# A change to a kernel

A Trainium2 kernel in raw Bass. Each change is traced through the code before it is run; then its result is given, and at the end why.

## The inputs

From the reference program:

~~~python
kernel_name = 'mk_perceiver_d1_seqx_r8_d2a0ea'
~~~

The reference program's inputs, by name, type and shape:

~~~text
x: float32 [128, 32, 128]
ctx_768: float32 [128, 257, 96]
L0_xattn_Wq: float32 [128, 1024]
L0_xattn_Wk: float32 [96, 1024]
L0_xattn_Wv: float32 [96, 1024]
L0_xattn_Wo: float32 [1024, 128]
L0_xattn_bo: float32 [128]
L0_attn_mix_k: float32 [1, 1, 128]
L0_attn_mix_v: float32 [1, 1, 128]
L0_attn_mix_r: float32 [1, 1, 128]
L0_attn_W_key: float32 [128, 128]
L0_attn_W_value: float32 [128, 128]
L0_attn_W_receptance: float32 [128, 128]
L0_attn_W_output: float32 [128, 128]
L0_attn_time_decay: float32 [16]
L0_attn_time_first: float32 [16]
L0_ffn_Wr: float32 [8, 128]
L0_ffn_br: float32 [8]
L0_ffn_W1: float32 [8, 512, 128]
L0_ffn_b1: float32 [8, 512]
L0_ffn_W2: float32 [8, 128, 512]
L0_ffn_b2: float32 [8, 128]
~~~

## The kernel

This version passes the check below. Parts that the changes do not touch are left out, as marked.

~~~python
from contextlib import ExitStack
import concourse.bass as bass
from concourse import mybir
ALU = mybir.AluOpType
ACT = mybir.ActivationFunctionType
AX = mybir.AxisListType
F32 = mybir.dt.float32
F16 = mybir.dt.float16
I32 = mybir.dt.int32
U32 = mybir.dt.uint32
P = 128
EPS = 1e-5
FMAX = 3.4028234663852886e38
def wait(eng, sem, value):
    if isinstance(value, int) and value <= 0:
        return
    eng.wait_ge(sem, value)
# ... lines 18 to 29 left out
def perceiver_layer_kernel(nc, x, ctx, ctxT, WqT, WkT, WvT, Wo, bo, mixT, W4T, WrT, br, W1T, b1T_d, W2T, b2, out):
    B, N, C = x.shape
    _, M, CC = ctx.shape
    HD = WqT.shape[0]
    H = 16
    D = HD // H
    SCALE = float(D) ** -0.5
    TOK = B * N
    G = TOK // P
    GB = P // N
    QT = H * N // P
    Q = H * N
    MC = M // P
    LAST = M - 1
    assert M == MC * P + 1 and Q == 512
    NP2 = 2
# ... lines 46 to 52 left out
    HS = C // H
    R3 = 3
    MG = 2
    MS = MG * GB
    MT = MG * P
    MCH = G // MG
    LR = R3 * QT
# ... lines 60 to 65 left out
    top = ExitStack()
    def sb(name, shape, dt=F32):
        return top.enter_context(nc.sbuf_tensor(name, shape, dt))
# ... lines 69 to 75 stand in the diff
        one = sb("one", [P, 1])
        ident = sb("ident", [P, P], F16)
        stats = sb("stats", [P, G, 6])
# ... lines 79 to 105 left out
        er = sb("er", [P, MT])
        er1 = sb("er1", [P, MT])
        esum = sb("esum", [P, MT])
        ekv = sb("ekv", [P, MT])
        fab = sb("fab", [P, 2, MT])
        cs = sb("cs", [P, 2, MS, N + 1])
# ... lines 112 to 154 left out
        s_ctx = [sem(f"s_ctx{i}") for i in range(NP2)]
# ... lines 156 to 160 left out
        s_ctxT = [sem(f"s_ctxT{i}") for i in range(NP2)]
        s_cTh = sem("s_cTh")
        s_z = [sem(f"s_z{i}") for i in range(NP2)]
# ... lines 164 to 167 left out
        s_S = sem("s_S")
        s_nmax = sem("s_nmax")
        s_exp = sem("s_exp")
# ... lines 171 to 173 left out
        s_elo = sem("s_elo")
        s_left = sem("s_left")
        s_L12 = sem("s_L12")
        s_T = sem("s_T")
        s_Th = sem("s_Th")
        s_Tl = sem("s_Tl")
# ... lines 180 to 183 left out
        s_res = sem("s_res")
# ... lines 185 to 188 left out
        s_m = {n: sem("m_" + n) for n in ("w", "zero", "stat", "mv", "rs", "rs2", "xd", "xn", "xT", "xc", "k", "v", "r", "ek", "er", "er1", "sum",
# ... lines 190 to 211 left out
        def asb(name, shape, dt=F32):
            return arena.enter_context(nc.sbuf_tensor(name, shape, dt))
# ... lines 214 to 221 left out
        NC8 = NP2 * GB
        chi = asb("chi", [P, NC8, MC, CC], F16)
        clo = asb("clo", [P, NC8, MC, CC], F16)
# ... lines 225 to 233 left out
        nmax = asb("nmax", [P, NP2, QT])
# ... lines 235 to 238 left out
        e12p = asb("e12p", [P, NP2, P], F16)
        Th = asb("Th", [P, NP2, MC, Q], F16)
        Tl = asb("Tl", [P, NP2, MC, Q], F16)
        L12 = asb("L12", [P, NP2, P], F16)
# ... lines 243 to 252 left out
        def lsb(name, shape, dt=F32):
            return late.enter_context(nc.sbuf_tensor(name, shape, dt))
        w1r = lsb("w1r", [P, E, FF])
        w2fr = lsb("w2fr", [P, E, FF])
        W1h = lsb("W1h", [P, E, FF], F16)
        W1l = lsb("W1l", [P, E, FF], F16)
        W2h = lsb("W2h", [P, E, FF], F16)
        W2l = lsb("W2l", [P, E, FF], F16)
# ... lines 261 to 265 left out
        tri = lsb("tri", [P, P], F16)
        onesh = lsb("onesh", [P, P], F16)
# ... lines 268 to 275 left out
        hot = lsb("hot", [P, G, E], F16)
# ... lines 277 to 279 left out
        before = lsb("before", [P, G, E])
# ... lines 281 to 294 left out
        xsh = lsb("xsh", [P, 2, P], F16)
        xsl = lsb("xsl", [P, 2, P], F16)
        hr = lsb("hr", [P, 2, FC, P])
        hh = lsb("hh", [P, UN, FC, P], F16)
        hl = lsb("hl", [P, UN, FC, P], F16)
        yb = lsb("yb", [P, UN, C + 1])
# ... lines 301 to 307 stand in the diff
        out_rows = out.rearrange("b n c -> (b n) c")
        sorted_rows = nc.dram_tensor("sorted_rows", [NT * P, RW], F32, kind="Internal").ap()
        ctx_main = ctx[:, 0:MC * P, :].rearrange("b (p s) c -> p b s c", s=MC)
        def heads(buf, k):
            return buf[:, :, :].rearrange("p (q two) c -> p two q c", two=2)[:, k % 2, 4 * (k // 2):4 * (k // 2) + 4, :]
        def where(it, j):
            return 8 * it + j, 2 * it + j // GB, j % GB, (j // GB) % NP2
        def pe_scores(n, par, b, s4, tiles):
            wait(nc.tensor, s_cTh, n + 1)
            wait(nc.tensor, s_cT, n + 1)
            for t in tiles:
                wait(nc.tensor, s_exp, QT * n + 1 if t == 3 else QT * (n - 1) + (t or 3) + 1)
                for k, (w, c) in enumerate(((qh, 0), (qh, 1), (ql, 0))):
                    last = nc.tensor.matmul(bank[SB[t]][:, 0:M], w[:, par, b, t * P:(t + 1) * P],
                                            cT[:, s4, c, 0:M], start=(k == 0), stop=(k == 2))
                last.then_inc(s_S, 1)
        QB = (0, 1, 2, 3)
        def pe_q(k, c, tok, b=3, free=None):
            wait(nc.tensor, s_ql, k if free is None else free)
            for hh in range(QT):
                h = QT * c + hh
                for k, (w, a) in enumerate(((Ahi, x1h), (Ahi, x1l), (Alo, x1h))):
# ... lines 330 to 344 stand in the diff
            for t in range(QT):
                last = nc.tensor.matmul(bank[6][0:CC, t * P:(t + 1) * P], Z[:, gp, b, t, :], L12[:, par, :],
# ... lines 347 to 362 stand in the diff
            last.then_inc(s_T, 1)
        def n_static(n):
            return n if isinstance(n, int) else None
        def exists(n, last=B):
            return not isinstance(n, int) or 0 <= n < last
        def pe_step(it, j):
            n, g, jj, gp = where(it, j)
            if exists(n + 1):
                if (j + 1) % GB == 0:
                    wait(nc.tensor, s_ql, n + 5)
                pe_scores(n + 1, ((j + 1) // GB) % NP2, (j + 1) % GB, (j + 1) % 4, (0, 1, 2))
# ... lines 374 to 393 stand in the diff
            pe_early(n)
            if exists(n):
                pe_probsT(n, n_par(j), 1)
        def chunk(it, back):
            c = it - back
            return c if exists(c, MCH) else None
        UNIT = {4: 1, 6: 2, 8: 3, 10: 4, 12: 5, 14: 6, 20: 7}
        def pe_early(n):
            n = n_static(n)
            if n is not None and -1 <= n < 3:
                k = n + 1
                wait(nc.tensor, s_ql, n + 6)
                wait(nc.tensor, s_wvo, 32)
                for a in range(4):
                    lo, pair = (k % 2) * D, k // 2 * 4 + a
                    last = nc.tensor.matmul(bank[3][0:CC, a * C:(a + 1) * C], wvT[lo:lo + D, pair, :],
                                            wo_r[lo:lo + D, pair, :], start=True, stop=True)
                last.then_inc(s_ab, 1)
            if n in UNIT:
                wait(nc.tensor, s_ql, n + 6)
                wait(nc.tensor, s_xn1, UNIT[n] + 1)
                pe_norm_T(UNIT[n] % 2, 3, s_x1T)
        def act_early(n):
            n = n_static(n)
            if n is not None and -1 <= n < 3:
                k = n + 1
                wait(nc.scalar, s_ab, 5 + k)
                nc.scalar.activation(heads(Bhi, k), bank[3][0:CC, :].rearrange("p (a c) -> p a c", a=4), ACT.Copy)\
                    .then_inc(s_abh, 1)
            if n in UNIT:
                act_x1h(UNIT[n])
# ... lines 425 to 435 left out
        def dve_x1l(u):
            wait(nc.vector, s_x1h, u + 1)
            nc.vector.tensor_tensor(x1l[:, T * u:T * (u + 1)], bank[3][:, :], x1h[:, T * u:T * (u + 1)],
                                    ALU.subtract).then_inc(s_x1l, 1)
        def dve_moments1(groups):
            for k in groups:
                if k % GQ == 0:
                    nc.vector.wait_ge(s_x[k // GQ], 16)
                nc.vector.bn_stats(stats[:, k, :], X[:, k, :]).then_inc(s_ln, 1)
# ... lines 445 to 447 left out
        def dve_norm1(u):
            wait(nc.vector, s_x1T, u - 1)
            wait(nc.vector, s_rst1, u // 2 + 1)
            for t in range(CT):
                k = CT * u + t
                last = nc.vector.tensor_scalar(xn[:, u % 2, t, :], X[:, k, :], mv1[:, k, 0:1], rst1[:, k:k + 1],
# ... lines 454 to 482 left out
        def dve_early_end(n):
            n = n_static(n)
            if n is not None and -1 <= n < 3:
                k = n + 1
                wait(nc.vector, s_abh, 5 + k)
                nc.vector.tensor_tensor(heads(Blo, k), bank[3][0:CC, :].rearrange("p (a c) -> p a c", a=4),
                                        heads(Bhi, k), ALU.subtract).then_inc(s_abl, 1)
# ... lines 490 to 509 left out
        def pool_bo(u):
            wait(nc.gpsimd, s_bob, 16)
            wait(nc.gpsimd, s_xn1, u + 1)
            xc = X[:, CT * u:CT * (u + 1), :]
            nc.gpsimd.tensor_tensor(xc, xc, bob[:, :].unsqueeze(1).broadcast_to([P, CT, C]), ALU.add).then_inc(s_bo, 1)
        def pool_early(n):
# ... lines 516 to 518 left out
            if n in UNIT:
                pool_bo(UNIT[n])
            if n == 3:
                pool_tables()
        def pool_tables():
# ... lines 524 to 529 left out
            nc.gpsimd.affine_select(out=bv, in_=bv, compare_op=ALU.is_ge, fill=0.0, base=0,
                                    pattern=[[-HS, H], [0, HS]], channel_multiplier=1).then_inc(s_tab, 1)
            nc.gpsimd.wait_ge(s_tab, 4)
            nc.gpsimd.affine_select(out=bv, in_=bv, compare_op=ALU.is_ge, fill=0.0, base=HS - 1,
                                    pattern=[[HS, H], [0, HS]], channel_multiplier=-1).then_inc(s_tab, 1)
            nc.gpsimd.memset(xT33[:, :, 0:1], 0.0).then_inc(s_m["zero"], 1)
            nc.gpsimd.memset(cs[:, :, :, 0:1], 0.0).then_inc(s_m["zero"], 1)
        def pe_mix_free(it, j):
            prev = n_static(it)
            prev = None if prev is None else 8 * it + j - 1
            if prev is not None and -1 <= prev < 3:
# ... lines 541 to 560 stand in the diff
            else:
# ... lines 562 to 575 stand in the diff
                if n_static(it) == 2:
                    wait(nc.tensor, s_m["w"], 2)
                    wait(nc.tensor, s_tab, 5)
# ... lines 579 to 582 left out
            if j == 5 and chunk(it, 3) is not None:
                c = it - 3
                pe_mix_bank(it, j, n)
                wait(nc.tensor, s_m["o"], c + 1)
                for t in range(MG):
# ... lines 588 to 604 stand in the diff
                nc.tensor.matmul(bank[3][:, 0:MT], w2T[:, 2, :], xm[:, 1, :], start=True, stop=True).then_inc(s_m["r"], 1)
        def n_par(j):
            return j % NP2
        def act_step(it, j):
            n, g, jj, gp = where(it, j)
            if exists(n - 1):
                wait(nc.scalar, s_PV, n - 2)
                for c in range(MC):
                    wait(nc.scalar, s_T, MC * (n - 1) + c + 1)
                    nc.scalar.activation(Th[:, n_par(j - 1), c, :], bank[4 + c][:, :], ACT.Copy).then_inc(s_Th, 1)
            for t in range(QT):
                if t == 2 and exists(n + 4):
                    if (j + 4) % GB == 0:
                        wait(nc.scalar, s_ctxT[((j + 4) // GB) % NP2],
                             16 * (it + 1 + ((j + 4) // GB - ((j + 4) // GB) % NP2) // NP2))
                    act_cT(n + 4, (j + 4) % 4, ((j + 4) // GB) % NP2, (j + 4) % GB)
# ... lines 621 to 627 stand in the diff
                if t == 2 and exists(n + 5):
                    act_q(n + 5, (gp + 1 + (jj + 1) // GB) % NP2, (j + 1) % GB)
            if exists(n - 1):
# ... lines 631 to 633 left out
                nc.scalar.activation(Oh[:, ((j - 1) // GB) % NP2, :, ((j - 1) % GB) * N:((j - 1) % GB + 1) * N],
                                     bank[6][0:CC, :].rearrange("p (h t) -> p h t", h=H), ACT.Copy).then_inc(s_Oh, 1)
            act_mix(it, j)
            act_early(n)
        def act_cT(n, s4, par, b):
# ... lines 639 to 662 stand in the diff
                nc.scalar.activation(er[:, :], bank[3][:, 0:MT], ACT.Exp, scale=-1.0).then_inc(s_m["er"], 1)
                wait(nc.scalar, s_m["dm"], c)
                wait(nc.scalar, s_m["er"], c + 1)
                nc.scalar.activation(er1[:, :], er[:, :], ACT.Copy, bias=1.0).then_inc(s_m["er1"], 1)
        def q_view(buf, par, c):
            return buf[:, par, :, c * P:(c + 1) * P].rearrange("p b (h t) -> p h b t", h=QT)
        def act_q(k, par, c, b=3):
            wait(nc.scalar, s_q, k + 1)
            wait(nc.scalar, s_S, QT * (k - c) - QT * GB)
            nc.scalar.activation(q_view(qh, par, c), bank[b][0:CC, :].rearrange("p (h b t) -> p h b t", h=QT, b=GB),
                                 ACT.Copy).then_inc(s_qh, 1)
        def dve_q(k, par, c, b=3):
            wait(nc.vector, s_qh, k + 1)
            nc.vector.tensor_tensor(q_view(ql, par, c), bank[b][0:CC, :].rearrange("p (h b t) -> p h b t", h=QT, b=GB),
# ... lines 677 to 690 stand in the diff
            dve_stat(it, j, g, jj, gp)
            dve_mix_a(it, j)
            if jj == 1 and exists(g - 2, G):
                wait(nc.vector, s_m["stat"], g - 1)
            if exists(n + 5):
                dve_q(n + 5, (gp + 1 + (jj + 1) // GB) % NP2, (j + 1) % GB)
            if jj == 1 and exists(g - 2, G):
                nc.vector.bn_aggr(mv[:, gp, :], stats2[:, gp, :]).then_inc(s_m["mv"], 1)
            dve_mix_b(it, j)
            dve_early(n)
            if exists(n + 1):
                wait(nc.vector, s_exp, QT * (n + 2))
                wait(nc.vector, s_pn, n)
                nc.vector.reciprocal(rsum[:, n_par(j + 1), :], sums[:, n_par(j + 1), :]).then_inc(s_rs, 1)
            dve_mix_c(it, j)
# ... lines 706 to 715 stand in the diff
                sl = (slice(None), ((j - 1) // GB) % NP2, slice(None), slice(((j - 1) % GB) * N, ((j - 1) % GB + 1) * N))
                nc.vector.tensor_tensor(Ol[sl], bank[6][0:CC, :].rearrange("p (h t) -> p h t", h=H), Oh[sl],
                                        ALU.subtract).then_inc(s_Ol, 1)
            dve_mix_end(it, j)
# ... lines 720 to 726 stand in the diff
                wait(nc.vector, s_m["res"], it - 2)
        def dve_stat(it, j, g, jj, gp):
            if jj == 1 and exists(g - 2, G):
                nc.vector.bn_stats(stats2[:, gp, :],
                                   X[:, bass.ds(g - 2, 1), :].rearrange("p o c -> p (o c)")).then_inc(s_m["stat"], 1)
            if j == 6 and chunk(it, 3) is not None:
                c = it - 3
                for t in range(MG):
                    nc.vector.bn_stats(stats[:, bass.ds(MG * c + t, 1), :].rearrange("p o s -> p (o s)"),
                                       X[:, bass.ds(MG * c + t, 1), :].rearrange("p o c -> p (o c)")).then_inc(s_m["stat3"], 1)
        def dve_scans(c, k, half):
            wait(nc.vector, s_m["st"], 2 * c - 1 + k)
            wait(nc.vector, s_m["fab"], 2 * c + 1 + k)
            for b in range(half * MS // 2, (half + 1) * MS // 2):
                last = nc.vector.tensor_tensor_scan(cs[:, 1 - k, b, 1:N + 1], onesn[:, :],
                                                    fab[:, 1 - k, b * N:(b + 1) * N], 0.0, ALU.mult, ALU.add)
            last.then_inc(s_m["cs"], 1)
        def dve_state(c, k):
            wait(nc.vector, s_m["sst"], 2 * c)
            wait(nc.vector, s_m["st"], 2 * c + 1 + k)
            nc.vector.tensor_scalar(scl[:, 1 - k, :], sraw[:, 1 - k, :], -FMAX, FMAX, ALU.max, ALU.min)\
                .then_inc(s_m["scl"], 1)
            wait(nc.vector, s_m["scl"], 2 * c + 1 + k)
# ... lines 750 to 760 stand in the diff
                wait(nc.vector, s_m["sst"], 2 * c + 1)
# ... lines 762 to 770 stand in the diff
                nc.vector.scalar_tensor_tensor(num[:, :], ekv[:, :], nlw[:, 1:2], sst[:, 0, :], ALU.mult, ALU.add)\
                    .then_inc(s_m["num"], 1)
                wait(nc.vector, s_m["rec"], c)
                wait(nc.vector, s_m["er1"], c + 1)
                wait(nc.vector, s_m["dn"], c + 1)
# ... lines 776 to 782 stand in the diff
                nc.vector.reciprocal(rec[:, :], denm[:, :]).then_inc(s_m["rec"], 1)
        def dve_mix_end(it, j):
            if j == 5 and chunk(it, 3) is not None:
                c = it - 3
                wait(nc.vector, s_m["y"], c + 1)
# ... lines 788 to 794 stand in the diff
                wait(nc.vector, s_m["ek"], c + 1)
                wait(nc.vector, s_m["v"], c + 1)
                nc.vector.tensor_tensor(ekv[:, :], ek[:, :], bank[3][:, 0:MT], ALU.mult).then_inc(s_m["ekv"], 1)
        def pool_prep(n, s8, par, b):
            wait(nc.gpsimd, s_PV, n - 7)
            nc.gpsimd.tensor_tensor(chi[:, s8, :, :], raw[:, par, b, :, :],
                                    one[:, 0:1].unsqueeze(2).broadcast_to([P, MC, CC]), ALU.mult)\
                .then_inc(s_chi, 1)
            wait(nc.gpsimd, s_chi, n + 1)
            nc.gpsimd.tensor_tensor(clo[:, s8, :, :], raw[:, par, b, :, :], chi[:, s8, :, :], ALU.subtract)\
                .then_inc(s_clo, 1)
        def pool_cT(n, s4, par, b):
            wait(nc.gpsimd, s_cTh, n + 1)
            nc.gpsimd.tensor_tensor(cT[:, s4, 1, 0:M], rawT[:, par, b, :], cT[:, s4, 0, 0:M], ALU.subtract)\
                .then_inc(s_cT, 1)
        def pool_step(it, j):
            n, g, jj, gp = where(it, j)
            if exists(n + 1):
                wait(nc.gpsimd, s_rs, n + 2)
                wait(nc.gpsimd, s_T, MC * n)
                par = n_par(j + 1)
                nc.gpsimd.tensor_tensor(Pn[:, par, :, :], Pe[:, par, :, :],
                                        rsum[:, par, :].unsqueeze(2).broadcast_to([P, QT, M]), ALU.mult)\
                    .then_inc(s_pn, 1)
                wait(nc.gpsimd, s_pn, n + 2)
                wait(nc.gpsimd, s_left, n)
                lastcol = Pn[:, par, :, LAST:M].rearrange("p t o -> p (t o)")
                e12 = e12p[:, par, 0:LR].rearrange("p (r t) -> p r t", t=QT)
                nc.gpsimd.tensor_tensor(e12[:, 0:R3:2, :], lastcol.unsqueeze(1).broadcast_to([P, 2, QT]),
                                        one[:, 0:1].unsqueeze(2).broadcast_to([P, 2, QT]), ALU.mult).then_inc(s_ehi, 1)
                wait(nc.gpsimd, s_ehi, n + 2)
                nc.gpsimd.tensor_tensor(e12[:, 1, :], lastcol, e12[:, 0, :], ALU.subtract).then_inc(s_elo, 1)
            if exists(n + 4):
                if (j + 4) % GB == 0:
                    wait(nc.gpsimd, s_ctx[((j + 4) // GB) % NP2], 16 * (it + 1 + ((j + 4) // GB - ((j + 4) // GB) % NP2) // NP2))
                pool_prep(n + 4, (j + 4) % NC8, ((j + 4) // GB) % NP2, (j + 4) % GB)
                if (j + 4) % GB == 0:
                    wait(nc.gpsimd, s_ctxT[((j + 4) // GB) % NP2],
                         16 * (it + 1 + ((j + 4) // GB - ((j + 4) // GB) % NP2) // NP2))
                pool_cT(n + 4, (j + 4) % 4, ((j + 4) // GB) % NP2, (j + 4) % GB)
            pool_mix(it, j)
            pool_early(n)
        def pool_mix(it, j):
            if j == 5 and chunk(it, 1) is not None:
# ... lines 839 to 855 left out
            if j == 6 and chunk(it, 1) is not None:
                c = it - 1
                nc.gpsimd.tensor_tensor(xd[:, :, :], X[:, bass.ds(MG * c, MG), :],
                                        mv[:, :, 0:1].broadcast_to([P, MG, C]), ALU.subtract).then_inc(s_m["xd"], 1)
                wait(nc.gpsimd, s_m["rs2"], c + 1)
# ... lines 861 to 878 stand in the diff
                wait(nc.gpsimd, s_m["dx"], c + 1)
                nc.gpsimd.tensor_tensor(mdx[:, :, :], dx[:, :].unsqueeze(1).broadcast_to([P, 2, MT]),
                                        mix[:, 1:3].unsqueeze(2).broadcast_to([P, 2, MT]), ALU.mult).then_inc(s_m["mdx"], 1)
                wait(nc.gpsimd, s_m["mdx"], c + 1)
# ... lines 883 to 903 stand in the diff
        def pipeline(eng, step):
            for i in range(4):
# ... lines 906 to 937 left out
        def dve_var(chain):
            chain.mark(nc.vector.tensor_tensor(tmpv[:, :], stats[:, :, 1], stats[:, :, 4], ALU.add))
            chain.mark(nc.vector.tensor_tensor(std[:, :], stats[:, :, 1], stats[:, :, 4], ALU.subtract))
# ... lines 941 to 956 left out
        def dve_norm(i, par, s):
            for t in range(CT):
                k = CT * i + t
                last = nc.vector.tensor_scalar(xn[:, par, t, :], X[:, bass.ds(k, 1), :].rearrange("p o c -> p (o c)"),
                                               mean[:, bass.ds(k, 1)],
                                               rst[:, bass.ds(k, 1)], ALU.subtract, ALU.mult)
# ... lines 963 to 968 left out
        def _(sp):
            GX = G // NQ
            def load_x(i):
                sp.dma_start(X[:, GX * i:GX * (i + 1), :], xt_dram[:, GX * i:GX * (i + 1), :]).then_inc(s_x[i], 16)
            def load_ctx(g, par):
                b0 = GB * g
                wait(sp, s_clo, GB * (g - 1))
                wait(sp, s_cT, GB * (g - 1))
                sp.dma_start(rawT[:, par, :, :], ctxT[bass.ds(b0, GB), :, :].rearrange("b c m -> c b m"))\
                    .then_inc(s_ctxT[par], 16)
                sp.dma_start(raw[:, par, :, 0:MC, :], ctx_main[:, bass.ds(b0, GB), :, :]).then_inc(s_ctx[par], 16)
            def load_z(g, par):
                wait(sp, s_PV, GB * (g - 1))
                for t in range(QT):
                    sp.dma_start(Z[t:LR:QT, par, :, t, :], zdram[:, bass.ds(GB * g, GB), :]).then_inc(s_z[par], 16)
            load_x(0)
            sp.dma_start(wkT[:, :, :], WkT.rearrange("(a p) c -> p a c", p=P)).then_inc(s_w, 16)
            sp.dma_start(wqT[:, :, :], WqT.rearrange("(a p) c -> p a c", p=P)).then_inc(s_w, 16)
            sp.dma_start(c256[:, :], ctx[:, LAST, :]).then_inc(s_c256, 16)
            load_ctx(0, 0)
            load_ctx(1, 1)
            sp.dma_start(bob[:, :], bo.rearrange("(o c) -> o c", o=1).broadcast_to([P, C])).then_inc(s_bob, 16)
            sp.dma_start(wvT[:, :, :], WvT.rearrange("(a p) c -> p a c", p=P)).then_inc(s_wvo, 16)
            sp.dma_start(wo_r[:, :, :], Wo.rearrange("(a p) c -> p a c", p=P)).then_inc(s_wvo, 16)
            sp.wait_ge(s_ch, 2)
            for r, part in enumerate((c256h, c256h, c256l)):
                sp.dma_start(zdram[r], part[:, :]).then_inc(s_zd, 16)
            for i in range(1, NQ):
                load_x(i)
            sp.dma_start(w2T[:, :, :], W4T).then_inc(s_w2, 16)
            sp.dma_start(mix[:, :], mixT).then_inc(s_w2, 16)
            sp.wait_ge(s_zd, 16 * R3)
            sp.wait_ge(s_raw0, 2)
            load_z(0, 0)
            load_z(1, 1)
            with sp.Fori(1, G // 2) as i:
# ... lines 1005 to 1011 stand in the diff
            sp.dma_start(b2b[:, :, 0:C], b2.rearrange("(o e) d -> o e d", o=1).broadcast_to([P, E, C])).then_inc(s_w3, 16)
            sp.wait_ge(s_ftab, 8)
            sp.dma_start(sorted_rows.rearrange("(t p) c -> p t c", p=P),
                         fill[:, :].unsqueeze(1).broadcast_to([P, NT, RW])).then_inc(s_fill, 16)
            for h in range(4):
                e2 = slice(E // 4 * h, E // 4 * (h + 1))
                sp.dma_start(w1r[:, e2, :], W1T[:, e2, :]).then_inc(s_w3r[h], 16)
                sp.dma_start(w2fr[:, e2, :], W2T[:, e2, :]).then_inc(s_w3r[h], 16)
            sp.wait_ge(s_sorted, 16 * G)
            def load_tile(s, u):
                wait(sp, s_t["xn"], s - UN + 1)
                wait(sp, s_t["yb"], s - UN + 1)
                sp.dma_start(xs[:, u, :], sorted_rows[bass.ds(P * s, P), :]).then_inc(s_xs[u], 16)
            for u in range(UN):
                load_tile(u, u)
            with sp.Fori(1, NT // UN) as i:
                for u in range(UN):
                    load_tile(UN * i + u, u)
            for u in range(UN):
                sp.wait_ge(s_store[u], 16 * (NT // UN))
        @block.gpsimd
        def _(pool):
# ... lines 1034 to 1038 left out
            for i, value in enumerate((EPS, -0.5, 1.5)):
                nc.gpsimd.memset(consts[:, i, :], value).then_inc(s_m["zero"], 1)
            pool.wait_ge(s_const, 1)
            nc.gpsimd.tensor_copy(ident[:, :], identf[:, :]).then_inc(s_const, 1)
            nc.gpsimd.memset(e12p[:, :, :], 0.0).then_inc(s_raw0, 1)
# ... lines 1044 to 1049 left out
            nc.gpsimd.tensor_tensor(c256l[:, :], c256[:, :], c256h[:, :], ALU.subtract).then_inc(s_ch, 1)
# ... lines 1051 to 1054 left out
            pool.wait_ge(s_ctx[0], 16)
            for b in range(GB - 1):
# ... lines 1057 to 1063 stand in the diff
            nc.gpsimd.memset(onesh[:, :], 1.0).then_inc(s_ftab, 1)
            nc.gpsimd.memset(onesr[:, :], 1.0).then_inc(s_ftab, 1)
# ... lines 1066 to 1084 left out
            for g in range(G):
                nc.gpsimd.indirect_dma_start(sorted_rows, bass.IndirectOffsetOnAxis(ap=pos[:, g:g + 1], axis=0),
                                             R[:, g, :], None, bounds_check=NT * P - 1).then_inc(s_sorted, 16)
            def pool_tile(it, u, expert):
# ... lines 1089 to 1091 left out
                if exists(s + 1, NT):
# ... lines 1093 to 1096 left out
                    nc.gpsimd.tensor_tensor(yb[:, w, :], xs[:, w, 0:C + 1],
                                            b2b[:, bass.ds(e, 1), :].rearrange("p o c -> p (o c)"), ALU.add)\
                        .then_inc(s_t["yb"], 1)
                if exists(s - 3, NT):
                    v = (u - 3) % UN
                    nc.gpsimd.indirect_dma_start(out_rows, bass.IndirectOffsetOnAxis(ap=idx[:, v:v + 1], axis=0),
# ... lines 1103 to 1106 left out
        def _(act):
            for k in range(4):
                act.wait_ge(s_ab, k + 1)
                nc.scalar.activation(heads(Ahi, k), bank[4 + k][:, 0:4 * CC].rearrange("p (a c) -> p a c", a=4), ACT.Copy,
# ... lines 1111 to 1130 left out
            def act_tile(it, u, expert):
                s = UN * it + u
                if exists(s, NT):
# ... lines 1134 to 1138 left out
                    for f in range(FC):
                        last = nc.scalar.activation(hr[:, v, f, :], bank[2 + v][:, f * P:(f + 1) * P], ACT.Relu,
                                                    bias=b1T[:, bass.ds(FC * e + f, 1)])
# ... lines 1142 to 1155 left out
        def _(pe):
# ... lines 1157 to 1159 left out
            for k in range(4):
                for a in range(4):
                    lo, pair = (k % 2) * D, k // 2 * 4 + a
                    last = nc.tensor.matmul(bank[4 + k][:, a * CC:(a + 1) * CC], wqT[lo:lo + D, pair, :],
# ... lines 1164 to 1168 left out
            pe_warm(6)
            pe.wait_ge(s_abl, 4)
            pe.wait_ge(s_x1l, 1)
# ... lines 1172 to 1178 stand in the diff
                if i < CH:
                    pe.wait_ge(s_f["xn"], i + 1)
                    wait(pe, s_f["xc"], i - 1)
# ... lines 1182 to 1191 left out
            for k, m in enumerate((tri, onesh)):
# ... lines 1193 to 1196 left out
            def pe_tile(it, u, expert):
                s = UN * it + u
                v = u % 2
                if exists(s, NT):
# ... lines 1201 to 1204 left out
                    for f in range(FC):
                        for k, (w, a) in enumerate(((W1h, xsh), (W1h, xsl), (W1l, xsh))):
                            last = nc.tensor.matmul(bank[2 + v][:, f * P:(f + 1) * P],
                                                    w[:, bass.ds(e, 1), f * P:(f + 1) * P].rearrange("p o c -> p (o c)"),
# ... lines 1209 to 1214 left out
                if exists(s - 2, NT):
# ... lines 1216 to 1219 left out
                    for f in range(FC):
                        for k, (a, w) in enumerate(((hh, W2h), (hh, W2l), (hl, W2h))):
                            last = nc.tensor.matmul(bank[4 + v][:, 0:C], a[:, (u - 2) % UN, f, :],
                                                    w[:, bass.ds(e, 1), f * P:(f + 1) * P].rearrange("p o c -> p (o c)"),
# ... lines 1224 to 1227 left out
        def _(dve):
            dve_moments1(range(GQ))
            for k in range(4):
                dve.wait_ge(s_abh, k + 1)
                nc.vector.scalar_tensor_tensor(heads(Alo, k), bank[4 + k][:, 0:4 * CC].rearrange("p (a c) -> p a c", a=4),
                                               SCALE, heads(Ahi, k), ALU.mult, ALU.subtract).then_inc(s_abl, 1)
# ... lines 1234 to 1303 left out
            def dve_tile(it, u, expert):
# ... lines 1305 to 1311 left out
                if exists(s + 3, NT):
# ... lines 1313 to 1315 left out
                    nc.vector.tensor_scalar(xsn[:, v, :], xs[:, w, 0:C], xs[:, w, C + 1:C + 2], xs[:, w, C + 2:C + 3],
                                            ALU.subtract, ALU.mult).then_inc(s_t["xn"], 1)
# ... lines 1318 to 1332 left out
def kernel(**inputs):
# ... lines 1334 to 1339 left out
    B, M, CC = ctx.shape
# ... lines 1341 to 1343 left out
    E, FF, _ = w1.shape
# ... lines 1345 to 1368 left out
~~~

## The check

Each version is built for the chip and then run in the instruction-level simulator with its race detector on. The run must end, and the outputs must be finite and agree with the reference within bounds. A version can fail by a data race, a semaphore race, a deadlock, NaN or inf, wrong values, a read of memory that it has not written, or a refusal by the build. The simulator fills memory that was never written with NaN and refuses most reads of bytes that still belong to an earlier tile.

## Change 1, to the kernel above

~~~diff
--- before.py
+++ after.py
@@ -69,7 +69,8 @@
     def sem(name):
         return top.enter_context(nc.semaphore(name))
     with top:
-        bank = [top.enter_context(nc.psum_tensor(f"bank{i}", [P, 512], F32)) for i in range(8)]
+        psum = top.enter_context(nc.psum_tensor("bank", [P, 8, 512], F32))
+        bank = [psum[:, i, :] for i in range(8)]
         R = sb("R", [P, G, RW])
         X = R[:, :, 0:C]
         identf = sb("identf", [P, P])
@@ -301,7 +302,7 @@
         yout = lsb("yout", [P, UN, C])
         idx = lsb("idx", [P, UN], U32)
         late.close()
-        bankh = [b[:, :].bitcast(F16) for b in bank]
+        last_T = bank[2].bitcast(F16)[:, 1024 - P:1024]
         zdram = nc.dram_tensor("last_rows", [R3, B, CC], F16, kind="Internal").ap()
         SB = (0, 1, 2, 0)
         xt_dram = x.rearrange("(g b) n c -> (b n) g c", b=GB)
@@ -330,15 +331,18 @@
                     last = nc.tensor.matmul(bank[b][0:CC, hh * P:(hh + 1) * P], w[:, h, :], a[:, tok],
                                             start=(k == 0), stop=(k == 2))
             last.then_inc(s_q, 1)
-        def pe_pv(n, par, s8, gp, b, pairs):
+        def pe_pv_high(n, par, s8):
             wait(nc.tensor, s_Ol, n)
-            k = 0
-            for w, p, s in ((chi, Th, s_Th), (clo, Th, None), (chi, Tl, s_Tl)):
+            for k, w in enumerate((chi, clo)):
                 for c in range(MC):
-                    if s is not None:
-                        wait(nc.tensor, s, MC * n + c + 1)
-                    nc.tensor.matmul(bank[6][0:CC, :], w[:, s8, c, :], p[:, par, c, :], start=(k == 0), stop=False)
-                    k += 1
+                    if k == 0:
+                        wait(nc.tensor, s_Th, MC * n + c + 1)
+                    nc.tensor.matmul(bank[6][0:CC, :], w[:, s8, c, :], Th[:, par, c, :],
+                                     start=(k == 0 and c == 0), stop=False)
+        def pe_pv_low(n, par, s8, gp, b, pairs):
+            wait(nc.tensor, s_Tl, n + 1)
+            for c in range(MC):
+                nc.tensor.matmul(bank[6][0:CC, :], chi[:, s8, c, :], Tl[:, par, c, :], start=False, stop=False)
             wait(nc.tensor, s_L12, n + 1)
             if b == 0:
                 wait(nc.tensor, s_z[gp], 16 * QT * pairs)
@@ -347,16 +351,15 @@
                                         start=False, stop=(t == QT - 1))
             last.then_inc(s_PV, 1)
         def pe_y(n, part, par):
-            wait(nc.tensor, s_res, n - 5)
             if n_static(n) == 5:
                 wait(nc.tensor, s_abl, 8)
             for h in range(part * QT, part * QT + QT):
                 for k, (o, w) in enumerate(((Oh, Bhi), (Oh, Blo), (Ol, Bhi))):
                     last = nc.tensor.matmul(bank[7][:, 512 - C:512], o[:, par, h, :], w[:, h, :],
-                                            start=(h == part * QT and k == 0), stop=(h == part * QT + QT - 1 and k == 2))
+                                            start=(h == 0 and k == 0), stop=(h == H - 1 and k == 2))
             last.then_inc(s_y, 1)
         def pe_probsT(n, par, c):
-            wait(nc.tensor, s_Tl, MC * (n - 1) + c + 1)
+            wait(nc.tensor, s_Tl, n)
             for t in range(QT):
                 last = nc.tensor.transpose(bank[4 + c][:, t * P:(t + 1) * P], Pn[:, par, t, c * P:(c + 1) * P],
                                            identf[:, :])
@@ -374,20 +377,23 @@
             if exists(n + 5):
                 pe_mix_free(it, j)
                 pe_q(n + 5, (j + 1) % GB, bass.ds(P * (g + 1 + (jj + 1) // GB), P))
+            if exists(n - 1):
+                pe_pv_high(n - 1, (j - 1) % NP2, (j - 1) % NC8)
             if exists(n + 1):
                 pe_scores(n + 1, ((j + 1) // GB) % NP2, (j + 1) % GB, (j + 1) % 4, (3,))
             if exists(n - 1):
-                pe_pv(n - 1, (j - 1) % NP2, (j - 1) % NC8, ((j - 1) // GB) % NP2, (j - 1) % GB,
-                      it + 1 + (j - 1) // NC8)
+                pe_pv_low(n - 1, (j - 1) % NP2, (j - 1) % NC8, ((j - 1) // GB) % NP2, (j - 1) % GB,
+                          it + 1 + (j - 1) // NC8)
             if exists(n - 5):
                 if jj == 1:
                     wait(nc.tensor, s_Ol, GB * g)
+                    wait(nc.tensor, s_res, g - 1)
                 wait(nc.tensor, s_L12, n if n_static(n) is None else min(n, B))
                 pe_y(n, (jj + 3) % GB, gp if jj == 0 else 1 - gp)
             if exists(n):
                 wait(nc.tensor, s_elo, n + 1)
                 wait(nc.tensor, s_L12, n)
-                nc.tensor.transpose(bankh[7][:, 0:P], e12p[:, n_par(j), :], ident[:, :]).then_inc(s_left, 1)
+                nc.tensor.transpose(last_T, e12p[:, n_par(j), :], ident[:, :]).then_inc(s_left, 1)
                 wait(nc.tensor, s_pn, n + 1)
                 pe_probsT(n, n_par(j), 0)
             pe_mix(it, j, n)
@@ -541,20 +547,20 @@
                 wait(nc.tensor, s_abl, 6 + prev)
             if prev in UNIT:
                 wait(nc.tensor, s_x1l, UNIT[prev] + 1)
-            if j == 0 and chunk(it, 2) is not None:
+            if j == 0 and chunk(it, 4) is not None:
+                wait(nc.tensor, s_m["res"], it - 3)
+            if j == 1 and chunk(it, 2) is not None:
                 wait(nc.tensor, s_m["xc"], it - 1)
-            if j == 1 and chunk(it, 2) is not None:
+            if j == 2 and chunk(it, 2) is not None:
                 wait(nc.tensor, s_m["ek"], it - 1)
+            if j == 3 and chunk(it, 2) is not None:
+                wait(nc.tensor, s_m["esum"], it - 1)
+            if j == 4 and chunk(it, 2) is not None:
+                wait(nc.tensor, s_m["ekv"], it - 1)
+            if j == 5 and chunk(it, 2) is not None:
+                wait(nc.tensor, s_m["er"], it - 1)
             if j == 6 and chunk(it, 3) is not None:
                 wait(nc.tensor, s_m["res"], it - 2)
-            if j == -1 and chunk(it, 4) is not None:
-                wait(nc.tensor, s_m["res"], it - 3)
-            if j == 2 and chunk(it, 2) is not None:
-                wait(nc.tensor, s_m["esum"], it - 1)
-            if j == 3 and chunk(it, 2) is not None:
-                wait(nc.tensor, s_m["ekv"], it - 1)
-            if j in (4, 5) and chunk(it, 2) is not None:
-                wait(nc.tensor, s_m["er"], it - 1)
         def pe_mix_bank(it, j, n):
             if exists(n + 5):
                 wait(nc.tensor, s_ql, n + 6)
@@ -562,14 +568,14 @@
                 wait(nc.tensor, s_ql, B)
                 pe_mix_free(it, j)
         def pe_mix(it, j, n):
-            if j == -1 and chunk(it, 2) is not None:
+            if j == 0 and chunk(it, 2) is not None:
                 c = it - 2
                 pe_mix_bank(it, j, n)
                 wait(nc.tensor, s_m["xn"], c + 1)
                 for t in range(MG):
                     last = nc.tensor.transpose(bank[3][:, t * P:(t + 1) * P], xn2[:, t, :], identf[:, :])
                 last.then_inc(s_m["xT"], 1)
-            if j == 0 and chunk(it, 2) is not None:
+            if j == 1 and chunk(it, 2) is not None:
                 c = it - 2
                 pe_mix_bank(it, j, n)
                 wait(nc.tensor, s_m["xc"], c + 1)
@@ -588,17 +594,17 @@
                     last = nc.tensor.matmul(bank[3][:, t * P:(t + 1) * P], oT[:, t * P:(t + 1) * P],
                                             w2T[:, 3, :], start=True, stop=True)
                 last.then_inc(s_m["y"], 1)
-            if j == 1 and chunk(it, 2) is not None:
+            if j == 2 and chunk(it, 2) is not None:
                 c = it - 2
                 pe_mix_bank(it, j, n)
                 wait(nc.tensor, s_m["ek"], c + 1)
                 nc.tensor.matmul(bank[3][:, 0:MT], blk[:, :], ek[:, :], start=True, stop=True).then_inc(s_m["sum"], 1)
-            if j == 2 and chunk(it, 2) is not None:
+            if j == 3 and chunk(it, 2) is not None:
                 c = it - 2
                 pe_mix_bank(it, j, n)
                 wait(nc.tensor, s_m["xm"], c + 1)
                 nc.tensor.matmul(bank[3][:, 0:MT], w2T[:, 1, :], xm[:, 0, :], start=True, stop=True).then_inc(s_m["v"], 1)
-            if j == 3 and chunk(it, 2) is not None:
+            if j == 4 and chunk(it, 2) is not None:
                 c = it - 2
                 pe_mix_bank(it, j, n)
                 wait(nc.tensor, s_m["xm"], c + 1)
@@ -621,7 +627,7 @@
                 if exists(n + 1):
                     if t == 0:
                         wait(nc.scalar, s_elo, n)
-                    wait(nc.scalar, s_nmax, QT * (n + 1) + t + 1)
+                    wait(nc.scalar, s_nmax, (QT - 1) * (n + 1) + max(t, 1))
                     nc.scalar.activation(Pe[:, n_par(j + 1), t, :], bank[SB[t]][:, 0:M], ACT.Exp,
                                          bias=nmax[:, n_par(j + 1), t:t + 1],
                                          accum_out=sums[:, n_par(j + 1), t:t + 1]).then_inc(s_exp, 1)
@@ -639,24 +645,24 @@
             wait(nc.scalar, s_S, QT * (n - 3))
             nc.scalar.activation(cT[:, s4, 0, 0:M], rawT[:, par, b, :], ACT.Copy).then_inc(s_cTh, 1)
         def act_mix(it, j):
-            if j == -1 and chunk(it, 2) is not None:
+            if j == 0 and chunk(it, 2) is not None:
                 c = it - 2
                 wait(nc.scalar, s_m["k"], c)
                 wait(nc.scalar, s_m["xm"], c)
                 wait(nc.scalar, s_m["xT"], c + 1)
                 nc.scalar.activation(xT33[:, :, 1:N + 1], time(bank[3][:, 0:MT]), ACT.Copy).then_inc(s_m["xc"], 1)
-            if j == 0 and chunk(it, 2) is not None:
+            if j == 1 and chunk(it, 2) is not None:
                 c = it - 2
                 wait(nc.scalar, s_m["ekv"], c)
                 wait(nc.scalar, s_m["k"], c + 1)
                 nc.scalar.activation(ek[:, :], bank[3][:, 0:MT], ACT.Exp).then_inc(s_m["ek"], 1)
-            if j == 1 and chunk(it, 2) is not None:
+            if j == 2 and chunk(it, 2) is not None:
                 c = it - 2
                 wait(nc.scalar, s_m["dn"], c)
                 wait(nc.scalar, s_m["fab"], 2 * c)
                 wait(nc.scalar, s_m["sum"], c + 1)
                 nc.scalar.activation(esum[:, :], bank[3][:, 0:MT], ACT.Copy).then_inc(s_m["esum"], 1)
-            if j == 3 and chunk(it, 2) is not None:
+            if j == 4 and chunk(it, 2) is not None:
                 c = it - 2
                 wait(nc.scalar, s_m["er1"], c)
                 wait(nc.scalar, s_m["r"], c + 1)
@@ -677,14 +683,18 @@
                                     q_view(qh, par, c), ALU.subtract).then_inc(s_ql, 1)
         def dve_step(it, j):
             n, g, jj, gp = where(it, j)
-            for kind, t in (("max", 0), ("max", 1), ("low", 0), ("max", 2), ("low", 1), ("max", 3)):
-                if kind == "low" and exists(n - 1):
-                    wait(nc.vector, s_Th, MC * (n - 1) + t + 1)
-                    nc.vector.tensor_tensor(Tl[:, n_par(j - 1), t, :], bank[4 + t][:, :], Th[:, n_par(j - 1), t, :],
-                                            ALU.subtract).then_inc(s_Tl, 1)
+            if exists(n + 1):
+                wait(nc.vector, s_S, QT * (n + 1) + 2)
+                nc.vector.tensor_reduce(nmax[:, n_par(j + 1), 0:2], psum[:, 0:2, 0:M], AX.X, ALU.max, negate=True)\
+                    .then_inc(s_nmax, 1)
+            if exists(n - 1):
+                wait(nc.vector, s_Th, MC * n)
+                nc.vector.tensor_tensor(Tl[:, n_par(j - 1), :, :], psum[:, 4:4 + MC, :], Th[:, n_par(j - 1), :, :],
+                                        ALU.subtract).then_inc(s_Tl, 1)
+            for t in (2, 3):
                 if t == 3:
                     dve_stat_waits(it, j, n, g, jj)
-                if kind == "max" and exists(n + 1):
+                if exists(n + 1):
                     wait(nc.vector, s_S, QT * (n + 1) + t + 1)
                     nc.vector.tensor_reduce(nmax[:, n_par(j + 1), t:t + 1], bank[SB[t]][:, 0:M], AX.X, ALU.max,
                                             negate=True).then_inc(s_nmax, 1)
@@ -706,10 +716,10 @@
             if exists(n):
                 wait(nc.vector, s_left, n + 1)
                 wait(nc.vector, s_PV, n - 1)
-                nc.vector.tensor_copy(L12[:, n_par(j), :], bankh[7][:, 0:P]).then_inc(s_L12, 1)
-            if exists(n - 5):
+                nc.vector.tensor_copy(L12[:, n_par(j), :], last_T).then_inc(s_L12, 1)
+            if exists(n - 5) and jj == 0:
                 wait(nc.vector, s_y, n - 4)
-                tile = X[:, bass.ds(g - (2 if jj == 0 else 1), 1), :].rearrange("p o c -> p (o c)")
+                tile = X[:, bass.ds(g - 2, 1), :].rearrange("p o c -> p (o c)")
                 nc.vector.tensor_tensor(tile, tile, bank[7][:, 512 - C:512], ALU.add).then_inc(s_res, 1)
             if exists(n - 1):
                 wait(nc.vector, s_Oh, n)
@@ -720,7 +730,7 @@
             dve_early_end(n)
         def dve_stat_waits(it, j, n, g, jj):
             if jj == 1 and exists(g - 2, G):
-                wait(nc.vector, s_res, GB * (g - 1))
+                wait(nc.vector, s_res, g - 1)
                 wait(nc.vector, s_m["mv"], g - 3)
                 wait(nc.vector, s_m["xd"], it - 1)
             if j == 6 and chunk(it, 3) is not None:
@@ -750,11 +760,13 @@
             nc.vector.scalar_tensor_tensor(sst[:, 1 - k, :], sraw[:, 1 - k, :], FMAX, scl[:, 1 - k, :],
                                            ALU.is_le, ALU.mult).then_inc(s_m["sst"], 1)
         def dve_mix_a(it, j):
-            if j in (3, 4) and chunk(it, 2) is not None:
-                dve_scans(it - 2, j - 3, 0)
-            if j in (5, 6) and chunk(it, 2) is not None:
-                dve_state(it - 2, j - 5)
+            if j in (4, 5) and chunk(it, 2) is not None:
+                dve_scans(it - 2, j - 4, 0)
+            if j == 6 and chunk(it, 2) is not None:
+                dve_state(it - 2, 0)
             if j == -1 and chunk(it, 3) is not None:
+                dve_state(it - 3, 1)
+            if j == 0 and chunk(it, 3) is not None:
                 c = it - 3
                 wait(nc.vector, s_m["dm"], c)
                 wait(nc.vector, s_m["esum"], c + 1)
@@ -762,9 +774,9 @@
                 nc.vector.scalar_tensor_tensor(den[:, :], esum[:, :], nlw[:, 1:2], sst[:, 1, :], ALU.mult, ALU.add)\
                     .then_inc(s_m["dn"], 1)
         def dve_mix_b(it, j):
-            if j in (3, 4) and chunk(it, 2) is not None:
-                dve_scans(it - 2, j - 3, 1)
-            if j == -1 and chunk(it, 3) is not None:
+            if j in (4, 5) and chunk(it, 2) is not None:
+                dve_scans(it - 2, j - 4, 1)
+            if j == 0 and chunk(it, 3) is not None:
                 c = it - 3
                 wait(nc.vector, s_m["o"], c)
                 wait(nc.vector, s_m["sst"], 2 * c + 2)
@@ -776,7 +788,7 @@
                 nc.vector.scalar_tensor_tensor(denm[:, :], den[:, :], 1e-6, er1[:, :], ALU.max, ALU.mult)\
                     .then_inc(s_m["dm"], 1)
         def dve_mix_c(it, j):
-            if j == 0 and chunk(it, 3) is not None:
+            if j == 1 and chunk(it, 3) is not None:
                 c = it - 3
                 wait(nc.vector, s_m["o"], c)
                 wait(nc.vector, s_m["dm"], c + 1)
@@ -788,7 +800,7 @@
                 xc = X[:, bass.ds(MG * c, MG), :]
                 nc.vector.tensor_tensor(xc, xc, bank[3][:, 0:MT].rearrange("p (t c) -> p t c", t=MG), ALU.add)\
                     .then_inc(s_m["res"], 1)
-            if j == 2 and chunk(it, 2) is not None:
+            if j == 3 and chunk(it, 2) is not None:
                 c = it - 2
                 wait(nc.vector, s_m["fab"], 2 * c)
                 wait(nc.vector, s_m["num"], c)
@@ -861,18 +873,18 @@
                 wait(nc.gpsimd, s_m["xd"], c + 1)
                 nc.gpsimd.tensor_tensor(xn2[:, :, :], xd[:, :, :], rst2[:, :].unsqueeze(2).broadcast_to([P, MG, C]),
                                         ALU.mult).then_inc(s_m["xn"], 1)
-            if j == -1 and chunk(it, 2) is not None:
+            if j == 0 and chunk(it, 2) is not None:
                 c = it - 2
                 wait(nc.gpsimd, s_m["xc"], c + 1)
                 nc.gpsimd.tensor_tensor(time(dx[:, :]), xT33[:, :, 1:N + 1], xT33[:, :, 0:N], ALU.subtract)\
                     .then_inc(s_m["dx"], 1)
-            if j == 0 and chunk(it, 3) is not None:
+            if j == 1 and chunk(it, 3) is not None:
                 c = it - 3
                 wait(nc.gpsimd, s_m["y"], c)
                 wait(nc.gpsimd, s_m["num"], c + 1)
                 wait(nc.gpsimd, s_m["rec"], c + 1)
                 nc.gpsimd.tensor_tensor(oT[:, :], num[:, :], rec[:, :], ALU.mult).then_inc(s_m["o"], 1)
-            if j == 0 and chunk(it, 2) is not None:
+            if j == 1 and chunk(it, 2) is not None:
                 c = it - 2
                 wait(nc.gpsimd, s_m["v"], c)
                 wait(nc.gpsimd, s_m["r"], c)
@@ -883,21 +895,21 @@
                 for k in range(2):
                     last = nc.gpsimd.tensor_tensor(time(xm[:, k, :]), time(mdx[:, k, :]), xT33[:, :, 0:N], ALU.add)
                 last.then_inc(s_m["xm"], 1)
-            if j == 1 and chunk(it, 2) is not None:
+            if j == 2 and chunk(it, 2) is not None:
                 c = it - 2
                 wait(nc.gpsimd, s_m["cs"], 4 * c)
                 wait(nc.gpsimd, s_m["esum"], c + 1)
                 nc.gpsimd.tensor_tensor(time(fab[:, 1, :]), time(esum[:, :]), over_seqs(iap[:, 1:N + 1]), ALU.mult)\
                     .then_inc(s_m["fab"], 1)
-            if j == 2 and chunk(it, 2) is not None:
+            if j == 3 and chunk(it, 2) is not None:
                 c = it - 2
                 wait(nc.gpsimd, s_m["ekv"], c + 1)
                 nc.gpsimd.tensor_tensor(time(fab[:, 0, :]), time(ekv[:, :]), over_seqs(iap[:, 1:N + 1]), ALU.mult)\
                     .then_inc(s_m["fab"], 1)
-            if j in (3, 4) and chunk(it, 2) is not None:
-                c, k = it - 2, 4 - j
+            if j in (4, 5) and chunk(it, 2) is not None:
+                c, k = it - 2, 5 - j
                 wait(nc.gpsimd, s_m["sst"], 2 * c)
-                wait(nc.gpsimd, s_m["cs"], 4 * c + 2 * (j - 2))
+                wait(nc.gpsimd, s_m["cs"], 4 * c + 2 * (j - 3))
                 nc.gpsimd.tensor_tensor(time(sraw[:, k, :]), cs[:, k, :, 0:N], over_seqs(apw[:, 0:N]), ALU.mult)\
                     .then_inc(s_m["st"], 1)
         LIT = B // 8
@@ -1005,7 +1017,7 @@
                 for par in range(NP2):
                     load_ctx(2 * i + par, par)
                     load_z(2 * i + par, par)
-            sp.wait_ge(s_res, GB * G)
+            sp.wait_ge(s_res, G)
             sp.dma_start(wrT[:, :], WrT).then_inc(s_small, 16)
             sp.dma_start(b1T[:, :], b1T_d).then_inc(s_small, 16)
             sp.dma_start(brb[:, :], br.rearrange("(o e) -> o e", o=1).broadcast_to([P, E])).then_inc(s_w3, 16)
@@ -1057,7 +1069,7 @@
                 pool_prep(b, b, 0, b)
             pool_bo(0)
             pipeline(nc.gpsimd, pool_step)
-            pool.wait_ge(s_res, GB * G)
+            pool.wait_ge(s_res, G)
             nc.gpsimd.iota(desc[:, :], pattern=[[-1, E]], base=E, channel_multiplier=0,
                            allow_small_or_imprecise_dtypes=True).then_inc(s_m["zero"], 1)
             nc.gpsimd.memset(tri[:, :], 1.0).then_inc(s_ftab, 1)
@@ -1172,7 +1184,7 @@
             for c in range(GB):
                 pe_q(c, c, slice(0, P), QB[c], 0)
             pipeline(nc.tensor, pe_step)
-            pe.wait_ge(s_res, GB * G)
+            pe.wait_ge(s_res, G)
             drain_mix(pe_step)
             pe.wait_ge(s_small, 32)
             for i in range(CH + 1):
~~~

### Trace

1. Hunks in order.
- `psum` is one [P,8,512] tensor and `bank[i]` are views of it.
- `last_T` replaces `bankh[7][:, 0:P]`: F16 columns 896..1023 of bank 2, which are fp32 columns 448..511.
- `pe_pv` splits into high and low parts (bank 6, `s_Th`, `s_Tl`, `s_L12`).
- `pe_y` becomes one 16-head group over four steps (bank 7, `s_res`).
- `pe_probsT` waits `s_Tl >= n` (banks 4, 5).
- `pe_step` reorders PV and adds `wait(s_res, g - 1)`.
- `pe_mix_free` and all mixer stages up to `r` move one j later (bank 3).
- ACT's `s_nmax` count changes.
- DVE fuses the first two maxima and both `Tl` subtractions.
- The residual add runs only at jj == 0.
- `dve_state(…,1)` moves to the next trip's j = -1, and Pool stages move by one.
- End waits become `s_res >= G`.

2. Shapes. PV uses bank 6 and probabilities use banks 4 + c, which fits MC = 2 and M = 257. The mixer stages run from j = -1 to j = 6, eight steps with n = 8·it + j. The heads and `heads(...)` slices fit QT = 4, and GB = 4 fits `LIT = B // 8` with two groups per trip. The new reduce reads [P,2,257] and writes [P,2]. The fused subtraction reads one PSUM input and one SBUF input, which the Vector engine allows.

3. Do the `s_nmax` counts agree? Three increments now come per tile. For tile m = n + 1 ACT waits 3m + 1, 3m + 1, 3m + 2, 3m + 3 for t = 0..3. For m = 0 these are 1, 1, 2, 3; for m = 10 they are 31, 31, 32, 33. The fused reduce waits `QT * (n + 1) + 2`, so both score tiles exist. This closes.

4. Do the `s_Tl` counts agree? One increment per tile follows `wait(nc.vector, s_Th, MC * n)`. `pe_pv_low(n - 1)` waits n, and `pe_probsT(n)` waits n, meaning tile n-1 is fully read from banks 4 and 5. Overwriting `Tl` is protected through `Th`, whose writer waits `s_PV, n - 2`. This closes.

5. The `pe_y` group. Parts are (jj+3)%4: n = 5 gives part 0 (start), 6 gives 1, 7 gives 2, and 8 gives 3 (stop). DVE at n = 8 waits `s_y >= 4` and adds into tile g-2 = 0, giving `s_res` = 1. PE at n = 9, g = 2, waits `s_res >= 1` before its next start. The last group ends with `s_res` = G. The Trainium skill's PSUM page says a 2-byte transpose clears the bank's written bits, and the transpose no longer sits in bank 7, so the partial sums survive. This closes.

6. Is bank 2 free when `last_T` is written? PE at step n writes scores n+1 into bank 2, and later transposes into columns 448..511 after `s_elo >= n + 1` and `s_L12 >= n`. DVE's `t == 2` reduce and ACT's `t == 2` exp of tile n+1 read columns 0..256 of bank 2. `s_elo >= n + 1` covers only the exps of tile n, and `s_Tl >= n` is posted before DVE's t = 2 reduce. Nothing orders the transpose after those reads. The bytes are disjoint, but the same PSUM page says two engines on one bank and quadrant collide even with disjoint columns. This is a possible conflict, dependent on timing and on how the bank rule is checked.

7. `L12` has the same exposure. DVE copies `last_T` of tile n while PE may write scores n+2 into bank 2, which wait only for `s_exp` of tile n+1, t = 2. The bytes are again disjoint and the bank is shared.

8. Mixer chain in bank 3. At trip it the chunk is c = it-2: j = 0 `xT`, 1 `k`, 2 `sum`, 3 `v`, 4 `r`. The free waits are j = 1 `xc`, 2 `ek`, 3 `esum`, 4 `ekv`, 5 `er`, each with it-1 = c+1. At j = 6 `res` frees `y`. Each write is released before the next step's `pe_q`. This part closes.

9. Mixer data on the other engines. `fab` is written at j = 2 and 3; scans at j = 4 and 5 wait 2c+1 and 2c+2. Pool's `cs` wait is 4c + 2(j-3), giving 4c+2 at j = 4 and 4c+4 at j = 5. `dve_state` consumes `st` 2c+1 at j = 6 and 2c+2 at the next j = -1, and `den` and `num` follow at j = 0. The overwrite of `esum` at j = 2 waits `dn >= c`. These counts close.

10. Who else uses bank 3 at the shifted steps? `UNIT = {4: 1, 6: 2, 8: 3, 10: 4, 12: 5, 14: 6, 20: 7}` is unchanged, and `pe_early(n)` runs right after `pe_mix(it, j, n)`. Step n = 20 is it = 2, j = 4. The old mixer had no bank 3 stage at j = 4: `r` was at j = 3, and `if j in (4, 5)` waited for `er` before reusing the bank. The new diff places `r` at j == 4.

11. Step it = 2, j = 4, c = 0 by hand. PE passes `pe_mix_free` (`ekv >= 1`), issues `pe_q(25)`, and in `pe_mix` waits `s_ql >= 26` and `xm >= 1`. It then issues `nc.tensor.matmul(bank[3][:, 0:MT], w2T[:, 2, :], xm[:, 1, :] ...)` with `m_r` += 1. Between `pe_mix` and `pe_early` no PE instruction touches bank 3.
`pe_early(20)` then waits `s_ql >= 26`, already met, and `s_xn1 >= 8`, and calls `pe_norm_T(1, 3, s_x1T)`. Neither wait mentions `m_er`.
ACT meanwhile waits `r >= 1` and runs `nc.scalar.activation(er[:, :], bank[3][:, 0:MT], ACT.Exp, scale=-1.0)`. `dve_x1l` and `act_x1h(7)` show that unit 7 is produced in bank 3, and `dve_x1l` reads all of `bank[3][:, :]`.

12. Could something hidden order the two? The body of `pe_norm_T` is left out, but its call passes only the xn slot, the bank and the semaphore to post. `s_xn1` is posted by DVE's `dve_norm1`, whose printed waits are `s_x1T` and `s_rst1`. The `er` wait appears only at j == 5, a step after the overwrite. Is n static here? `n_static(it) == 2` is tested for the `w` wait and UNIT holds 20, so trip 2 is unrolled. The suspicion stands: PE overwrites bank 3 columns 0..255 while ACT may still be reading `r`.

13. Deadlock check. The fused max precedes `Tl` on DVE, PE's `pv_high` needs only earlier `Ol` and `Th`, and score tile 3 needs exp 0, which needs the fused max. No cycle is visible.

14. Weighing. The unordered write and read of the same bank 3 bytes at n = 20 is present on every schedule as a missing order. Wrong receptance gates (`er`) would be its consequence. The bank 2 sharing is a second fault of the same kind, met at earlier steps if banks are tracked. Both point to a data race.

Verdict before the run: it fails with a data race (chance of passing: 6 in 100).

### Result

The version failed with a data race.

~~~text
PsumBankConflict: PSUM bank conflict (core 0): PE WRITE(bank) and the earlier Activation READ(bank) both use PSUM bank 2, partitions 0-31, and nothing orders them: the earlier instruction is Activation instruction #23 and engine PE is only synchronized with Activation instructions through #20.
Prior Instruction I-2224 : ACT Activation wait:S[s_nmax]>=5 out=[dt.float32@Pe_set+1542:[[2056, 128], [1, 257]], dt.float32@sums_set+6:[[8, 128], [1, 1]]] in=[dt.float32@bank_set+1024:[[4096, 128], [1, 257]], dt.float32@nmax_set+6:[[8, 128], [1, 1]], 1, 0] func=ActivationFunctionType.Exp  update:S[s_exp]++1
Current Instruction I-5417 :  PE Matmult wait:S[s_elo]>=1 out=[dt.float16@bank_set+2944:[[8192, 128], [1, 128]]] in=[dt.float16@ident_set:[[128, 128], [1, 128]], dt.float16@e12p_set:[[256, 128], [1, 128]]] start_tensor_calc=True stop_tensor_calc=True is_transpose=True tile_size=(128, 128) tile_position=(0, 0)  update:S[s_left]++1
~~~

## Trying a fix

Step 6 found it: the PE transpose waiting for `s_elo` >= 1 (n = 0) writes bank 2, unordered after Activation's tile 1, t = 2 read, waiting for `s_nmax` >= 5. Step 7's copy and steps 11 and 12's bank 3 write likewise need ordering waits.

~~~diff
--- before.py
+++ after.py
@@ -319,4 +319,6 @@
             for t in tiles:
                 wait(nc.tensor, s_exp, QT * n + 1 if t == 3 else QT * (n - 1) + (t or 3) + 1)
+                if t == 2:
+                    wait(nc.tensor, s_L12, n - 1)
                 for k, (w, c) in enumerate(((qh, 0), (qh, 1), (ql, 0))):
                     last = nc.tensor.matmul(bank[SB[t]][:, 0:M], w[:, par, b, t * P:(t + 1) * P],
@@ -394,4 +396,6 @@
                 wait(nc.tensor, s_elo, n + 1)
                 wait(nc.tensor, s_L12, n)
+                if exists(n + 1):
+                    wait(nc.tensor, s_exp, QT * (n + 1) + 3)
                 nc.tensor.transpose(last_T, e12p[:, n_par(j), :], ident[:, :]).then_inc(s_left, 1)
                 wait(nc.tensor, s_pn, n + 1)
@@ -419,4 +423,5 @@
                 wait(nc.tensor, s_ql, n + 6)
                 wait(nc.tensor, s_xn1, UNIT[n] + 1)
+                wait(nc.tensor, s_m["er"], n // 8 - 1)
                 pe_norm_T(UNIT[n] % 2, 3, s_x1T)
         def act_early(n):
~~~

`s_exp` >= 4(n + 1) + 3 puts both bank 2 readers before the transpose, and `s_L12` >= n - 1 puts the copy before the next scores. At n = 20, `s_m["er"]` >= 1 protects `r`; earlier units wait for nothing. The `exists(n + 1)` guard avoids an impossible last count. No wait needs a later PE instruction in the printed order. Left-out mixer lines and another hidden bank conflict remain the main risks. Chance of passing: 82 in 100.

The patched version passed the check.

The run confirms that the three waits together satisfy the check; the patched version was not run on a chip. The patch cures the bank 2 conflict and keeps the whole change. In bank 2 it makes the transpose wait for exp t = 2, and the next t = 2 scores wait for the `L12` copy. No run tested a hunk alone, so those for step 7 and bank 3 are unproven; the latter rests on the left-out `pe_norm_T`. Moving the transpose back to bank 7 would forfeit the four-step sum.

## Why change 1 failed

The rule that decides is the bank rule, and the Trainium skill's PSUM page agrees: a TensorE write and a ScalarE read at the same time in one bank and quadrant collide even at disjoint columns. Before the change the transpose used `bankh[7][:, 0:P]`, where `s_L12` covered the copy and `wait(nc.tensor, s_res, n - 5)` the earlier residual reads. On a chip, overlapping accesses would raise `PSUM_COLLISION` and can corrupt the read, by that page.

The trace in hindsight. The verdict before the run was right. Step 6 decided it: it named the bank, the t = 2 exp of tile n+1 and the insufficient `s_elo` wait. Its "possible conflict, dependent on timing" understates it: the missing order is there on every schedule, from n = 0.

Step 14 put bank 3 first and the bank 2 sharing second, but bank 2 is the reported fault, at n = 0 against n = 20; its "met at earlier steps if banks are tracked" was right. The result settles step 6's doubt about how banks are checked.

Steps 11 and 12, bank 3 at n = 20, rest partly on the left-out `pe_norm_T`, and no run reported them. The patched version adds the `er` wait there, so its pass does not show whether that race was real; by the printed lines it is likely. Step 7's exposure is closed there too, by the `s_L12` wait before the t = 2 scores, and was likewise never reported by itself.

To carry over. When a PSUM result moves into spare columns of another bank, list the accesses to that whole bank, reads and writes, that touch the same quadrants. For each pair on two different engines that includes a new access, find what orders one before the other, directly or through other waits. Disjoint columns give no protection.
